# A change to a kernel

A Trainium2 kernel in Tile for eight cores. Each change is traced through the code before it is run; then its result is given, and at the end why.

## The reference

~~~python
import numpy as np
import jax
import jax.numpy as jnp
def _softmax(x, axis=-1):
    return jax.nn.softmax(x, axis=axis)
def _gelu(x):
    return jax.nn.gelu(x, approximate=True)
def _silu(x):
    return jax.nn.silu(x)
def _sigmoid(x):
    return jax.nn.sigmoid(x)
def _layernorm(x, axis=-1, eps=1e-05):
    m = jnp.mean(x, axis=axis, keepdims=True)
    v = jnp.var(x, axis=axis, keepdims=True)
    return (x - m) / jnp.sqrt(v + eps)
def _scatter_add(tgt, idx, src, axis=0):
    return tgt.at[idx].add(src)
def _segment_sum(src, seg, n):
    return jax.ops.segment_sum(src, seg, n)
kernel_name = 'mk_sandwich_d1_jaxref_r4_343e3b'
def setup_float32(seed: int=0):
    np.random.seed(seed)
    _w = jnp.asarray
    def _L0_attn_setup():
        import jax, jax.numpy as jnp
        import numpy as np
        H = 16
        G = 4
        THETA = 10000.0
        def _rope(x, cos, sin):
            x0 = x[..., ::2]
            x1 = x[..., 1::2]
            r0 = x0 * cos - x1 * sin
            r1 = x0 * sin + x1 * cos
            return jnp.stack([r0, r1], axis=-1).reshape(x.shape)
        key = jax.random.key(0)
        ks = jax.random.split(key, 5)
        B, S, D = (2, 512, 256)
        return {'x': jax.random.normal(ks[0], (B, S, D), jnp.float32), 'Wq': jax.random.normal(ks[1], (D, D), jnp.float32) * 0.02, 'Wk': jax.random.normal(ks[2], (D, D // G), jnp.float32) * 0.02, 'Wv': jax.random.normal(ks[3], (D, D // G), jnp.float32) * 0.02, 'Wo': jax.random.normal(ks[4], (D, D), jnp.float32) * 0.02}
    _L0_attn_in = _L0_attn_setup()
    def _L0_ffn_setup():
        import jax, jax.numpy as jnp
        import numpy as np
        THRESH_FACTOR = 0.7
        def ternary_quantize(w):
            delta = THRESH_FACTOR * jnp.mean(jnp.abs(w))
            return jnp.where(w > delta, 1.0, jnp.where(w < -delta, -1.0, 0.0)).astype(w.dtype)
        key = jax.random.key(0)
        k1, k2, k3 = jax.random.split(key, 3)
        B, S, D_IN, D_OUT = (8, 1024, 256, 256)
        inp = {'input': jax.random.normal(k1, (B, S, D_IN), dtype=jnp.float32), 'weight': jax.random.normal(k2, (D_OUT, D_IN), dtype=jnp.float32) * (1.0 / np.sqrt(D_IN)), 'alpha': jnp.ones((1,), dtype=jnp.float32), 'bias': jax.random.normal(k3, (D_OUT,), dtype=jnp.float32) * (1.0 / np.sqrt(D_IN))}
        return inp
    _L0_ffn_in = _L0_ffn_setup()
    _d = {'L0_attn_x': _L0_attn_in['x'], 'L0_attn_Wq': _L0_attn_in['Wq'], 'L0_attn_Wk': _L0_attn_in['Wk'], 'L0_attn_Wv': _L0_attn_in['Wv'], 'L0_attn_Wo': _L0_attn_in['Wo'], 'L0_ffn_weight': _L0_ffn_in['weight'], 'L0_ffn_alpha': _L0_ffn_in['alpha'], 'L0_ffn_bias': _L0_ffn_in['bias']}
    _x0 = _d['L0_attn_x']
    _d['L0_attn_x'] = jax.random.normal(jax.random.fold_in(jax.random.key(0), 1), (8, 1024, 256), dtype=_x0.dtype)
    del _x0
    return _d
def reference_float32(L0_attn_x, L0_attn_Wq, L0_attn_Wk, L0_attn_Wv, L0_attn_Wo, L0_ffn_weight, L0_ffn_alpha, L0_ffn_bias):
    def _L0_attn_ref(x, Wq, Wk, Wv, Wo):
        import jax, jax.numpy as jnp
        import numpy as np
        H = 16
        G = 4
        THETA = 10000.0
        def _rope(x, cos, sin):
            x0 = x[..., ::2]
            x1 = x[..., 1::2]
            r0 = x0 * cos - x1 * sin
            r1 = x0 * sin + x1 * cos
            return jnp.stack([r0, r1], axis=-1).reshape(x.shape)
        B, S, D = x.shape
        hd = D // H
        Hkv = H // G
        q = x @ Wq
        k = x @ Wk
        v = x @ Wv
        k = jnp.repeat(k.reshape(B, S, Hkv, hd), G, axis=2)
        v = jnp.repeat(v.reshape(B, S, Hkv, hd), G, axis=2)
        inv = 1.0 / THETA ** (jnp.arange(0, D, 2, dtype=jnp.float32) / D)
        ang = jnp.arange(S, dtype=jnp.float32)[:, None] * inv[None, :]
        q = _rope(q, jnp.cos(ang)[None], jnp.sin(ang)[None])
        angk = ang[:, :hd // 2]
        k = _rope(k, jnp.cos(angk)[None, :, None, :], jnp.sin(angk)[None, :, None, :])
        q = q.reshape(B, S, H, hd).transpose(0, 2, 1, 3)
        k = k.transpose(0, 2, 1, 3)
        v = v.transpose(0, 2, 1, 3)
        scores = jnp.einsum('bhqd,bhkd->bhqk', q, k) / jnp.sqrt(jnp.float32(D))
        p = jax.nn.softmax(scores, axis=-1)
        o = jnp.einsum('bhqk,bhkd->bhqd', p, v)
        o = o.transpose(0, 2, 1, 3).reshape(B, S, D)
        return o @ Wo
    def _L0_ffn_ref(input, weight, alpha, bias):
        import jax, jax.numpy as jnp
        import numpy as np
        THRESH_FACTOR = 0.7
        def ternary_quantize(w):
            delta = THRESH_FACTOR * jnp.mean(jnp.abs(w))
            return jnp.where(w > delta, 1.0, jnp.where(w < -delta, -1.0, 0.0)).astype(w.dtype)
        w_ternary = ternary_quantize(weight)
        w_eff = w_ternary * alpha
        out = jnp.einsum('bsd,od->bso', input, w_eff) + bias
        return out
    x = L0_attn_x
    x = x + _layernorm(_L0_attn_ref(_layernorm(x, axis=-1), L0_attn_Wq, L0_attn_Wk, L0_attn_Wv, L0_attn_Wo), axis=-1)
    x = x + _layernorm(_L0_ffn_ref(_layernorm(x, axis=-1), L0_ffn_weight, L0_ffn_alpha, L0_ffn_bias), axis=-1)
    return x
_drawn_inputs = setup_float32
def setup_float32(seed=0):
    import zlib
    import numpy as np
    out = dict(_drawn_inputs(seed))
    spreads = {}
    factors = {'L0_attn_Wq': 3.738, 'L0_attn_Wk': 3.697, 'L0_ffn_bias': 8.0}
    for name, (base, spread) in spreads.items():
        noise = np.random.default_rng([zlib.crc32(name.encode()), seed]).standard_normal(out[name].shape)
        drawn = base * np.exp(spread * noise) if base else spread * noise
        out[name] = jnp.asarray(drawn.astype(out[name].dtype))
    for name, factor in factors.items():
        out[name] = (out[name] * factor).astype(out[name].dtype)
    return out
def setup_inputs():
    return {k: jnp.asarray(v).astype(jnp.bfloat16) for k, v in setup_float32(0).items()}
def reference(**inputs):
    out = reference_float32(**{k: v.astype(jnp.float32) for k, v in inputs.items()})
    return jax.tree.map(lambda v: v.astype(jnp.bfloat16), out)
~~~

## The kernel

This version passes the check below.

~~~python
import numpy as np
import ml_dtypes
from concourse import mybir
B, S, D = 8, 1024, 256
H, G, HKV, HD = 16, 4, 4, 16
NT = 8
CHUNKS = [(0, 2), (2, 4), (4, 6), (6, 7), (7, 8)]
LAG = 1
AF = mybir.ActivationFunctionType
ALU = mybir.AluOpType
AX = mybir.AxisListType
def input_shard_spec():
    return {"L0_attn_x": (("core_a", "core_b", "hbm"), None, None)}
def _tables():
    inv = (1.0 / np.power(np.float32(10000.0), np.arange(0, D, 2, dtype=np.float32) / np.float32(D))).astype(np.float32)
    tok = np.arange(S).reshape(128, NT).T.reshape(-1)
    ang = (tok.astype(np.float32)[:, None] * inv[None, :]).astype(np.float32).astype(np.float64)
    cos, sin = np.cos(ang), np.sin(ang)
    sign = np.where(np.arange(HD) % 2 == 0, -1.0, 1.0)
    q = np.zeros((128, HKV, S))
    for g in range(HKV):
        for hh in range(G):
            f = (g * G + hh) * (HD // 2) + np.arange(HD) // 2
            q[hh * 32:hh * 32 + 16, g] = cos[:, f].T
            q[hh * 32 + 16:hh * 32 + 32, g] = (sin[:, f] * sign[None, :]).T
    k = np.zeros((128, S))
    f = np.arange(HD) // 2
    for g in range(HKV):
        k[g * 16:g * 16 + 16] = cos[:, f].T
        k[64 + g * 16:64 + g * 16 + 16] = (sin[:, f] * sign[None, :]).T
    rep = np.zeros((128, HKV, 128))
    for g in range(HKV):
        for c in range(128):
            rep[g * 16 + c % 16, g, c] = 1.0
            rep[64 + g * 16 + c % 16, g, c] = 1.0
    bf = ml_dtypes.bfloat16
    return q.astype(bf), k.astype(bf), rep.astype(bf), np.eye(128).astype(bf)
def kernel(tc, ins, outs):
    nc = tc.nc
    bf, f32 = mybir.dt.bfloat16, mybir.dt.float32
    qtab_np, ktab_np, rep_np, id_np = _tables()
    qtab_d = nc.inline_tensor(qtab_np, name="qtab")
    ktab_d = nc.inline_tensor(ktab_np, name="ktab")
    rep_d = nc.inline_tensor(rep_np, name="rep")
    id_d = nc.inline_tensor(id_np, name="ident")
    x_d = ins["L0_attn_x"]
    out_d = outs[0]
    groups = [list(range(8))]
    ET = mybir.EngineType
    PE, DVE, ACT, POOL = ET.PE, ET.DVE, ET.Activation, ET.Pool
    import contextlib
    with contextlib.ExitStack() as es:
        cst = es.enter_context(tc.sbuf_pool(name="cst", bufs=1))
        wk = es.enter_context(tc.sbuf_pool(name="wk", bufs=4))
        pp = es.enter_context(tc.sbuf_pool(name="pp", bufs=7))
        sp = es.enter_context(tc.psum_pool(name="sp", bufs=2))
        avp = es.enter_context(tc.psum_pool(name="avp", bufs=1))
        mp = es.enter_context(tc.psum_pool(name="mp", bufs=1))
        x_sb = cst.tile([128, NT, D], bf, name="x_sb")
        xv = x_d[0].rearrange("(p t) d -> p t d", p=128)
        ident = cst.tile([128, 128], bf, name="ident")
        wk_raw = cst.tile([128, 2, 64], bf, name="wk_raw")
        wq_raw = cst.tile([128, 2, D], bf, name="wq_raw")
        ktab = cst.tile([128, S], bf, name="ktab_sb")
        rep = cst.tile([128, HKV, 128], bf, name="rep_sb")
        qtab = cst.tile([128, HKV, S], bf, name="qtab_sb")
        wv = cst.tile([128, 2, 64], bf, name="wv")
        wo = cst.tile([128, 2, D], bf, name="wo")
        fw = cst.tile([128, 2, D], bf, name="fw")
        bias = cst.tile([128, D], bf, name="bias")
        alpha = cst.tile([128, 1], bf, name="alpha")
        warm = cst.tile([128, 1], f32, name="warm")
        eps = cst.tile([128, 1], f32, name="eps")
        nc.vector.memset(eps[:], 1e-5)
        def wview(k):
            return ins[k][:, :].rearrange("(j p) n -> p j n", p=128)
        c0 = CHUNKS[0][1] * 128
        nc.scalar.dma_start(out=wk_raw[:], in_=wview("L0_attn_Wk"))
        nc.scalar.dma_start(out=wq_raw[:], in_=wview("L0_attn_Wq"))
        nc.scalar.activation(warm[:], eps[:], AF.Sqrt)
        nc.gpsimd.dma_start(out=ident[:], in_=id_d[:])
        nc.sync.dma_start(out=x_sb[:, 0:2], in_=xv[:, 0:2])
        nc.sync.dma_start(out=x_sb[:, 2:4], in_=xv[:, 2:4])
        nc.sync.dma_start(out=ktab[:], in_=ktab_d[:])
        nc.sync.dma_start(out=rep[:], in_=rep_d[:])
        nc.sync.dma_start(out=qtab[:, 0, 0:c0], in_=qtab_d[:, 0, 0:c0])
        nc.sync.dma_start(out=x_sb[:, 4:6], in_=xv[:, 4:6])
        nc.sync.dma_start(out=x_sb[:, 6:8], in_=xv[:, 6:8])
        nc.sync.dma_start(out=wv[:], in_=wview("L0_attn_Wv"))
        nc.sync.dma_start(out=qtab[:, 1:, 0:c0], in_=qtab_d[:, 1:, 0:c0])
        nc.sync.dma_start(out=qtab[:, :, c0:], in_=qtab_d[:, :, c0:])
        nc.sync.dma_start(out=wo[:], in_=wview("L0_attn_Wo"))
        nc.sync.dma_start(out=fw[:], in_=wview("L0_ffn_weight"))
        nc.sync.dma_start(out=bias[:], in_=ins["L0_ffn_bias"][None, :].to_broadcast([128, D]))
        nc.sync.dma_start(out=alpha[:], in_=ins["L0_ffn_alpha"][None, :].to_broadcast([128, 1]))
        nhalf = cst.tile([128, 8], f32, name="nhalf")
        nc.vector.memset(nhalf[:], -0.5)
        vext = cst.tile([128, NT, HKV, 17], bf, name="vext")
        nc.vector.memset(vext[:, :, :, 16:17], 1.0)
        onesm = cst.tile([128, 128], f32, name="onesm")
        nc.vector.memset(onesm[:], 0.7 / (D * D))
        wkk = cst.tile([128, 2, 2, 64], bf, name="wkk")
        wqq = [cst.tile([128, 2, G, 2, HD], bf, name=f"wqq{g}") for g in range(HKV)]
        def stack_k():
            nc.gpsimd.tensor_copy(wkk[:, :, 0], wk_raw[:])
            for e in range(2):
                nc.gpsimd.tensor_copy(wkk[:, :, 1].rearrange("p j (c e) -> p j c e", e=2)[:, :, :, e],
                                      wk_raw[:].rearrange("p j (c e) -> p j c e", e=2)[:, :, :, 1 - e])
        def stack_q(g):
            for j in range(2):
                wq_v = wq_raw[:, j, g * 64:(g + 1) * 64].rearrange("p (h c) -> p h c", c=HD)
                nc.gpsimd.tensor_copy(wqq[g][:, j, :, 0], wq_v)
                for e in range(2):
                    nc.gpsimd.tensor_copy(wqq[g][:, j, :, 1].rearrange("p h (c e) -> p h c e", e=2)[:, :, :, e],
                                          wq_v.rearrange("p h (c e) -> p h c e", e=2)[:, :, :, 1 - e])
        xnT = cst.tile([128, 2, S], bf, name="xnT")
        krep = cst.tile([128, HKV, S], bf, name="krep")
        qrot = cst.tile([128, HKV, S], bf, name="qrot")
        def bank(big, dt, shape):
            n = int(np.prod(shape))
            per = 512 if dt == f32 else 1024
            if big == 2:
                t = avp.tile([128, per], dt, name="av")
            elif big:
                t = sp.tile([128, 3 * per], dt, name="s_ps")
            else:
                t = mp.tile([128, per], dt, name="m_ps")
            v = t[:, 0:n]
            if len(shape) == 2:
                v = v.rearrange("p (a b) -> p a b", a=shape[0])
            if len(shape) == 3:
                v = v.rearrange("p (a b c) -> p a b c", a=shape[0], b=shape[1])
            return v
        sd0 = []
        def rstd_act(mv, n, nm):
            sd = wk.tile([128, n], f32, name=f"sd{nm}")
            nc.scalar.activation(sd[:], mv[:, :, 1], AF.Sqrt, bias=eps[:, 0:1])
            sd0.append(sd)
            r = wk.tile([128, n], f32, name=f"r{nm}")
            nc.vector.reciprocal(r[:], sd[:])
            return r
        def rstd_pool(mv, n, nm):
            ve = wk.tile([128, n], f32, name=f"ve{nm}")
            nc.gpsimd.tensor_scalar(ve[:], mv[:, :, 1], 1e-5, 1.0, ALU.add, ALU.mult)
            r = wk.tile([128, n], f32, name=f"rp{nm}")
            nc.gpsimd.tensor_tensor(r[:], ve[:], nhalf[:, 0:n], ALU.pow)
            return r
        def stats(srcs, nm):
            n = len(srcs)
            st = wk.tile([128, n, 6], f32, name=f"st_{nm}")
            mv = wk.tile([128, n, 2], f32, name=f"mv_{nm}")
            for i, s in enumerate(srcs):
                nc.vector.bn_stats(st[:, i], s)
            for i, s in enumerate(srcs):
                nc.vector.bn_aggr(mv[:, i], st[:, i])
            return mv
        def q_proj(g, t0, t1, big=False):
            n = (t1 - t0) * 128
            cs = slice(t0 * 128, t1 * 128)
            q_ps = bank(big, f32, [n])
            for j in range(2):
                nc.tensor.matmul(q_ps, lhsT=wqq[g][:, j].rearrange("p h a c -> p (h a c)"),
                                 rhs=xnT[:, j, cs], start=j == 0, stop=j == 1)
            nc.vector.tensor_tensor(qrot[:, g, cs], q_ps, qtab[:, g, cs], ALU.mult)
        kp = cst.tile([128, S], bf, name="kp")
        def k_rep(g, t0, t1, act, big):
            cs = slice(t0 * 128, t1 * 128)
            kr_ps = bank(big, f32, [(t1 - t0) * 128])
            nc.tensor.matmul(kr_ps, lhsT=rep[:, g], rhs=kp[:, cs], start=True, stop=True)
            if act:
                nc.scalar.copy(krep[:, g, cs], kr_ps)
            else:
                nc.vector.tensor_copy(krep[:, g, cs], kr_ps)
        def v_proj(t0, n):
            v_ps = bank(0, f32, [n, 64])
            for i in range(n):
                t = t0 + i
                for j in range(2):
                    nc.tensor.matmul(v_ps[:, i], lhsT=xnT[:, j, t * 128:(t + 1) * 128], rhs=wv[:, j], start=j == 0, stop=j == 1)
            nc.vector.tensor_copy(vext[:, t0:t0 + n, :, 0:16], v_ps.rearrange("p t (g c) -> p t g c", g=HKV))
        xc = cst.tile([128, NT, D], f32, name="xc")
        mvs = {}
        fr = {}
        FB = {0: 1, 2: 2, 4: 0, 6: 2}
        def f_st(t0):
            st = wk.tile([128, 2, 6], f32, name=f"st_x{t0}")
            for i in range(2):
                nc.vector.bn_stats(st[:, i], x_sb[:, t0 + i])
            fr[t0] = st
        def f_ag(t0):
            mv = cst.tile([128, 2, 2], f32, name=f"mv_x{t0}")
            for i in range(2):
                nc.vector.bn_aggr(mv[:, i], fr[t0][:, i])
                mvs[t0 + i] = mv[:, i, 0:1]
            fr[t0] = rstd_act(mv, 2, f"x{t0}") if t0 == 0 else rstd_pool(mv, 2, f"x{t0}")
        def f_xn(t0):
            fr[t0] = [fr[t0]]
            for i in range(2):
                t = t0 + i
                xn = wk.tile([128, D], bf, name="xn")
                nc.vector.tensor_scalar(xn[:], x_sb[:, t], mvs[t], fr[t0][0][:, i:i + 1], ALU.subtract, ALU.mult)
                fr[t0].append(xn)
        def f_tr(t0):
            xT_ps = bank(FB[t0], bf, [2, 256])
            for i in range(2):
                for j in range(2):
                    nc.tensor.transpose(xT_ps[:, j, i * 128:(i + 1) * 128], fr[t0][1 + i][:, j * 128:(j + 1) * 128], ident[:])
            fr[t0] = xT_ps
        def f_copy(t0):
            nc.vector.tensor_copy(xnT[:, :, t0 * 128:(t0 + 2) * 128], fr[t0])
        def f_kmm(t0):
            cs = slice(t0 * 128, (t0 + 2) * 128)
            k_ps = bank(2 if t0 == 0 else FB[t0], f32, [256])
            for j in range(2):
                nc.tensor.matmul(k_ps, lhsT=wkk[:, j].rearrange("p a c -> p (a c)"), rhs=xnT[:, j, cs], start=j == 0, stop=j == 1)
            fr[t0] = k_ps
        def f_kmul(t0):
            cs = slice(t0 * 128, (t0 + 2) * 128)
            nc.vector.tensor_tensor(kp[:, cs], fr[t0], ktab[:, cs], ALU.mult)
        def k_rep2(t0, where):
            cs = slice(t0 * 128, (t0 + 2) * 128)
            kr_ps = bank(where, f32, [2, 256])
            for g in range(2):
                nc.tensor.matmul(kr_ps[:, g], lhsT=rep[:, g], rhs=kp[:, cs], start=True, stop=True)
            for g in range(2):
                nc.vector.tensor_copy(krep[:, g, cs], kr_ps[:, g])
        woc = cst.tile([128, 2, D], bf, name="woc")
        wT = cst.tile([128, 2, D], bf, name="wT")
        bc = cst.tile([128, D], f32, name="bc")
        def centre(dst, src, nm):
            n = src.shape[1]
            sm = wk.tile([128, n], f32, name=f"sm{nm}")
            nc.vector.tensor_reduce(sm[:], src, axis=AX.X, op=ALU.add)
            nc.vector.tensor_scalar(sm[:], sm[:], 1.0 / D, None, ALU.mult)
            for j in range(n):
                nc.vector.tensor_scalar(dst[:, j], src[:, j], sm[:, j:j + 1], None, ALU.subtract)
        tern = []
        def ternary():
            rs = wk.tile([128, 1], f32, name="rs")
            nc.vector.tensor_reduce(rs[:], fw[:].rearrange("p a b -> p (a b)"), axis=AX.X, op=ALU.add, apply_absolute_value=True)
            d_ps = bank(False, f32, [1])
            nc.tensor.matmul(d_ps, lhsT=onesm[:], rhs=rs[:], start=True, stop=True)
            dl = wk.tile([128, 2], f32, name="dl")
            nc.vector.tensor_copy(dl[:, 0:1], d_ps)
            nc.vector.tensor_scalar(dl[:, 1:2], d_ps, -1.0, None, ALU.mult)
            al = wk.tile([128, 1], f32, name="al")
            nc.vector.tensor_copy(al[:], alpha[:])
            ta = wk.tile([128, 2, D], bf, name="ta")
            tb = wk.tile([128, 2, D], bf, name="tb")
            nc.vector.tensor_scalar(ta[:], fw[:], dl[:, 0:1], al[:, 0:1], ALU.is_gt, ALU.mult)
            nc.vector.tensor_scalar(tb[:], fw[:], dl[:, 1:2], al[:, 0:1], ALU.is_lt, ALU.mult)
            nc.vector.tensor_tensor(ta[:], ta[:], tb[:], ALU.subtract)
            tern.append(ta)
        def ternary2():
            ta = tern[0]
            w_ps = bank(False, bf, [2, D])
            for jo in range(2):
                for ji in range(2):
                    nc.tensor.transpose(w_ps[:, ji, jo * 128:(jo + 1) * 128], ta[:, jo, ji * 128:(ji + 1) * 128], ident[:])
            wt = wk.tile([128, 2, D], bf, name="wt")
            nc.vector.tensor_copy(wt[:], w_ps)
            centre(wT, wt[:], "t")
        res = cst.tile([128, NT, D], bf, name="res")
        on = cst.tile([128, NT, D], bf, name="on")
        items = []
        group_of = {}
        for ci, (t0, t1) in enumerate(CHUNKS):
            kpb = 4 // (t1 - t0)
            gps = [(0, 1), (2, 3)] if ci == 0 else [(g,) for g in range(HKV)]
            for gp in gps:
                for k0 in range(0, NT, kpb):
                    for g in gp:
                        for h in range(G):
                            items.append((ci, g, h, list(range(k0, k0 + kpb))))
                for g in gp:
                    group_of[ci, g] = gp
        batches = [items[0:3], items[3:6], items[6:8]] + [items[i:i + 3] for i in range(8, len(items), 3)]
        live = {}
        def scores(b):
            its = batches[b]
            s_ps = sp.tile([128, 3, 512], f32, name="s_ps")
            for k in range(4):
                for i, (ci, g, h, ks) in enumerate(its):
                    t0, t1 = CHUNKS[ci]
                    n = (t1 - t0) * 128
                    if k < len(ks):
                        nc.tensor.matmul(s_ps[:, i, k * n:(k + 1) * n], lhsT=krep[32 * h:32 * h + 32, g, ks[k] * 128:(ks[k] + 1) * 128],
                                         rhs=qrot[32 * h:32 * h + 32, g, t0 * 128:t1 * 128], start=True, stop=True)
            live[b] = s_ps
        def expo(b):
            p_sb = pp.tile([128, 3, 512], bf, name="p_sb")
            m = len(batches[b])
            nc.scalar.activation(p_sb[:, 0:m], live[b][:, 0:m], AF.Exp, scale=1.0 / 16.0)
            live[b] = p_sb
        avs = {}
        def opens(b, i):
            ci, g, h, ks = batches[b][i]
            return h == 0 and ks[0] == 0 and g == group_of[ci, g][0]
        def av(b, i):
            ci, g, h, ks = batches[b][i]
            gp = group_of[ci, g]
            t0, t1 = CHUNKS[ci]
            nq = t1 - t0
            nh = G * len(gp)
            hh = (g - gp[0]) * G + h
            n = nq * 128
            if opens(b, i):
                avs[ci, gp] = avp.tile([128, 512], f32, name="av")
            avv = avs[ci, gp][:, 0:nq * nh * 17].rearrange("p (t h c) -> p t h c", t=nq, h=nh)
            for k, kt in enumerate(ks):
                for q in range(nq):
                    first = kt == 0 and hh == 0 and q == 0
                    last = kt == NT - 1 and hh == nh - 1 and q == nq - 1
                    nc.tensor.matmul(avv[:, q, hh], lhsT=live[b][:, i, k * n + q * 128:k * n + (q + 1) * 128], rhs=vext[:, kt, g],
                                     start=first, stop=last, skip_group_check=True)
            if last:
                rc = wk.tile([128, nq, nh, 1], f32, name=f"rc{nq}")
                nc.vector.reciprocal(rc[:], avv[:, :, :, 16:17])
                nc.vector.tensor_tensor(on[:, t0:t1, gp[0] * 64:(gp[-1] + 1) * 64].rearrange("p t (h c) -> p t h c", h=nh),
                                        avv[:, :, :, 0:16], rc[:].to_broadcast([128, nq, nh, 16]), ALU.mult)
        def post(t, n, big, part=None):
            rstd = rstd_act if big else rstd_pool
            st = {}
            ts = range(n)
            def s1():
                onT = wk.tile([128, n, 2, 128], bf, name=f"onT{n}")
                o_ps = bank(big, bf, [n, 2, 128])
                for i in ts:
                    for j in range(2):
                        nc.tensor.transpose(o_ps[:, i, j], on[:, t + i, j * 128:(j + 1) * 128], ident[:])
                nc.vector.tensor_copy(onT[:], o_ps)
                st["onT"] = onT
            def s2(i):
                if i == 0:
                    st["y"] = bank(big, f32, [n, D])
                y_ps = st["y"]
                for j in range(2):
                    nc.tensor.matmul(y_ps[:, i], lhsT=st["onT"][:, i, j], rhs=woc[:, j], start=j == 0, stop=j == 1)
                if i < n - 1:
                    return
                mv = stats([y_ps[:, i] for i in ts], f"y{n}")
                r = rstd(mv, n, f"y{n}")
                st["xb"] = wk.tile([128, n, D], bf, name=f"xb{n}")
                st["x1"] = wk.tile([128, n, D], f32, name=f"x1{n}")
                for i in ts:
                    nc.vector.scalar_tensor_tensor(st["xb"][:, i], y_ps[:, i], r[:, i:i + 1], xc[:, t + i], ALU.mult, ALU.add)
                for i in ts:
                    nc.vector.scalar_tensor_tensor(st["x1"][:, i], y_ps[:, i], r[:, i:i + 1], x_sb[:, t + i], ALU.mult, ALU.add)
            def s3():
                t_ps = bank(big, bf, [n, 2, 128])
                for i in ts:
                    for j in range(2):
                        nc.tensor.transpose(t_ps[:, i, j], st["xb"][:, i, j * 128:(j + 1) * 128], ident[:])
                xT = wk.tile([128, n, 2, 128], bf, name=f"xT{n}")
                nc.vector.tensor_copy(xT[:], t_ps)
                st["xT"] = xT
                mv = stats([st["xb"][:, i] for i in ts], f"w{n}")
                st["r2"] = rstd(mv, n, f"w{n}")
            def s4(i):
                if i == 0:
                    st["z"] = bank(big, f32, [n, D])
                z_ps = st["z"]
                for j in range(2):
                    nc.tensor.matmul(z_ps[:, i], lhsT=st["xT"][:, i, j], rhs=wT[:, j], start=j == 0, stop=j == 1)
                if i < n - 1:
                    return
                z = wk.tile([128, n, D], f32, name=f"z{n}")
                for i in ts:
                    nc.vector.scalar_tensor_tensor(z[:, i], z_ps[:, i], st["r2"][:, i:i + 1], bc[:], ALU.mult, ALU.add)
                mv = stats([z[:, i] for i in ts], f"z{n}")
                r = rstd(mv, n, f"z{n}")
                for i in ts:
                    nc.vector.scalar_tensor_tensor(res[:, t + i], z[:, i], r[:, i:i + 1], st["x1"][:, i], ALU.mult, ALU.add)
            return [s1] + [lambda i=i: s2(i) for i in ts] + [s3] + [lambda i=i: s4(i) for i in ts]
        lst = {}
        def last_early(t):
            o_ps = bank(0, bf, [128])
            nc.tensor.transpose(o_ps, on[:, t, 0:128], ident[:])
            lst["T"] = wk.tile([128, 2, 128], bf, name="onTl")
            nc.vector.tensor_copy(lst["T"][:, 0], o_ps)
        def rstd_sq(src, nm):
            junk = wk.tile([128, D], bf, name="junk")
            ss = wk.tile([128, 1], f32, name=f"ss{nm}")
            nc.scalar.activation(junk[:], src, AF.Square, accum_out=ss[:])
            sd = wk.tile([128, 1], f32, name=f"sl{nm}")
            nc.scalar.activation(sd[:], ss[:], AF.Sqrt, bias=eps[:, 0:1], scale=1.0 / D)
            r = wk.tile([128, 1], f32, name=f"rl{nm}")
            nc.vector.reciprocal(r[:], sd[:])
            return r
        def last_y0():
            lst["y"] = bank(1, f32, [D])
            nc.tensor.matmul(lst["y"], lhsT=lst["T"][:, 0], rhs=woc[:, 0], start=True, stop=False)
        def last(t):
            o_ps = bank(0, bf, [128])
            nc.tensor.transpose(o_ps, on[:, t, 128:256], ident[:])
            nc.vector.tensor_copy(lst["T"][:, 1], o_ps)
            y_ps = lst["y"]
            nc.tensor.matmul(y_ps, lhsT=lst["T"][:, 1], rhs=woc[:, 1], start=False, stop=True)
            r = rstd_sq(y_ps, "y")
            xb = wk.tile([128, D], bf, name="xbl")
            nc.vector.scalar_tensor_tensor(xb[:], y_ps, r[:, 0:1], xc[:, t], ALU.mult, ALU.add)
            t_ps = bank(0, bf, [2, 128])
            for j in range(2):
                nc.tensor.transpose(t_ps[:, j], xb[:, j * 128:(j + 1) * 128], ident[:])
            xT = wk.tile([128, 2, 128], bf, name="xTl")
            nc.vector.tensor_copy(xT[:], t_ps)
            r2 = rstd_sq(xb[:], "w")
            z_ps = bank(1, f32, [D])
            for j in range(2):
                nc.tensor.matmul(z_ps, lhsT=xT[:, j], rhs=wT[:, j], start=j == 0, stop=j == 1)
            x1 = wk.tile([128, D], f32, name="x1l")
            nc.vector.scalar_tensor_tensor(x1[:], y_ps, r[:, 0:1], x_sb[:, t], ALU.mult, ALU.add)
            z = wk.tile([128, D], f32, name="zl")
            nc.vector.scalar_tensor_tensor(z[:], z_ps, r2[:, 0:1], bc[:], ALU.mult, ALU.add)
            r = rstd_sq(z[:], "z")
            nc.vector.scalar_tensor_tensor(res[:, t], z[:], r[:, 0:1], x1[:], ALU.mult, ALU.add)
        def send(t0, t1):
            n = (t1 - t0) * D
            ev = cst.tile([128, 8, n], bf, name=f"ev{t0}")
            src = res[:, t0:t1].rearrange("p t d -> p (t d)")
            with tc.collective(replica_groups=groups, shared_outs=[ev[:]], sems=1) as cc:
                (recv,) = cc.sems
                inc = cc.remote_dma_broadcast_einops(ev[:], src, remote_sem=recv, repeat="R p f -> S p R f")
                cc.wait_inc(recv, inc, acquire=[ev[:]])
            ov = out_d.rearrange("r (p t) d -> p r t d", p=128)
            nc.sync.dma_start(out=ov[:, :, t0:t1], in_=ev[:].rearrange("p r (t d) -> p r t d", d=D))
        nb = len(batches)
        start_of = {}
        for b, its in enumerate(batches):
            for ci, g, h, ks in its:
                start_of.setdefault((ci, g), b)
        bg = {}
        def at(b, fn):
            bg.setdefault(min(max(b, 0), nb - 1), []).append(fn)
        for i, fn in enumerate([
            lambda: q_proj(2, 0, 2), lambda: k_rep(2, 0, 4, False, False), lambda: k_rep(2, 4, 8, False, False),
            lambda: q_proj(3, 0, 2), lambda: k_rep(3, 0, 4, False, False), lambda: k_rep(3, 4, 8, False, False),
            lambda: q_proj(0, 2, 4), lambda: q_proj(1, 2, 4), ternary, lambda: q_proj(2, 2, 4), lambda: q_proj(3, 2, 4), ternary2,
        ]):
            at(6 + i + (i > 8), fn)
        at(9, lambda: centre(woc, wo[:], "o"))
        at(11, lambda: centre(bc[:, None], bias[:, None], "b"))
        qs = [(g, t0) for t0 in (4, 6) for g in range(HKV)]
        for i, (g, t0) in enumerate(qs):
            at(start_of[1 + i // 4, 0] + (1, 2, 3, 15)[i % 4], lambda g=g, t0=t0: q_proj(g, t0, t0 + 2))
        for ci in range(len(CHUNKS) - 1):
            t0, t1 = CHUNKS[ci]
            n = t1 - t0
            b0 = start_of[ci + 1, 0] + LAG + n
            offs = (0, 1, 2, 5, 7, 8, 11) if n == 2 else (0, 1, 4, 5, 7)
            for off, s in zip(offs, post(t0, n, False)):
                at(b0 + off, s)
            at(b0 + offs[-1], lambda t0=t0, t1=t1: send(t0, t1))
        tl = CHUNKS[-1][0]
        at(nb - 2, lambda: last_early(tl))
        with tc.manual_schedule(engines={PE}):
            with tc.manual_schedule(engines={DVE, ACT, POOL}):
                stack_k()
                stack_q(0)
                f_st(0)
                f_ag(0)
                nc.scalar.activation(warm[:], sd0[0][:, 0:1], AF.Exp)
                f_xn(0)
                f_tr(0)
                f_st(2)
                f_ag(2)
                stack_q(1)
                f_copy(0)
                f_kmm(0)
                f_kmul(0)
                q_proj(0, 0, 2)
                k_rep(0, 0, 2, True, True)
                f_xn(2)
                k_rep(1, 0, 2, False, True)
                q_proj(1, 0, 2)
                f_st(4)
                scores(0)
                expo(0)
                f_tr(2)
                scores(1)
                expo(1)
                f_copy(2)
                f_ag(4)
                f_kmm(2)
                f_st(6)
                scores(2)
                expo(2)
                f_kmul(2)
                f_ag(6)
                f_xn(4)
                k_rep2(2, 2)
                f_tr(4)
                scores(3)
                expo(3)
                f_copy(4)
                f_kmm(4)
                f_xn(6)
                scores(4)
                expo(4)
                f_tr(6)
                f_kmul(4)
                k_rep2(4, 0)
                f_copy(6)
                f_kmm(6)
                scores(5)
                expo(5)
                f_kmul(6)
                v_proj(0, 4)
                k_rep2(6, 2)
                v_proj(4, 4)
                for g in range(2, HKV):
                    stack_q(g)
            tc.no_sync_barrier()
            for t in range(NT):
                nc.gpsimd.tensor_scalar(xc[:, t], x_sb[:, t], mvs[t], 1.0, ALU.subtract, ALU.mult)
            queue = []
            done_av = 0
            for b in range(5, nb):
                if b < nb - 1:
                    scores(b + 1)
                if b > 5:
                    expo(b)
                if b == nb - 1:
                    nc.scalar.activation(warm[:], live[b][:, 0, 0:1], AF.Sqrt)
                while done_av <= b - LAG:
                    queue += [(done_av, i) for i in range(len(batches[done_av]))]
                    done_av += 1
                npop = 0
                while queue:
                    qb, qi = queue[0]
                    if (opens(qb, qi) and qb == b - LAG and 0 < qb) or npop >= 5:
                        break
                    queue.pop(0)
                    npop += 1
                    av(qb, qi)
                for fn in bg.get(b, []):
                    fn()
            last_y0()
            queue += [(nb - 1, i) for i in range(len(batches[nb - 1]))]
            for qb, qi in queue:
                av(qb, qi)
            last(tl)
        send(tl, tl + 1)
~~~

## The check

Each version is built for the chip and then run in the instruction-level simulator with its race detector on. The run must end, and the outputs must be finite and agree with the reference within bounds. A version can fail by a data race, a semaphore race, a deadlock, NaN or inf, wrong values, a read of memory that it has not written, or a refusal by the build. The simulator fills memory that was never written with NaN and refuses most reads of bytes that still belong to an earlier tile. Tile gives a tile its slot at its first write; tiles of one tag take their slots in the order in which the code first writes them, while other ready work may be reordered; a deadlock over slots is found when the kernel is built. The race detector takes semaphore waits and drains, with what follows from them, as order. Queue order serves between TensorE's matmuls and transposes, except in the row-tile case below; on another engine it does not order a compute instruction's write after an earlier compute instruction's read, whatever the distance. It also counts as data races, when nothing orders them, two engines on one PSUM bank and 32-partition quadrant, reads included; two matmuls from different row tiles of one tiling mode into one bank and quadrant; and two Pool instructions in which different Q7 cores both read or both write the same 16 partitions, the cores being counted from each operand's start partition. A wait on an engine's compute instruction covers its earlier compute instructions. Most reads of SBUF or PSUM bytes last written under another tensor's name are refused, padding included.

## Change 1, to the kernel above

~~~diff
--- before.py
+++ after.py
@@ -52,7 +52,7 @@
     with contextlib.ExitStack() as es:
         cst = es.enter_context(tc.sbuf_pool(name="cst", bufs=1))
         wk = es.enter_context(tc.sbuf_pool(name="wk", bufs=4))
-        pp = es.enter_context(tc.sbuf_pool(name="pp", bufs=7))
+        pp = es.enter_context(tc.sbuf_pool(name="pp", bufs=8))
         sp = es.enter_context(tc.psum_pool(name="sp", bufs=2))
         avp = es.enter_context(tc.psum_pool(name="avp", bufs=1))
         mp = es.enter_context(tc.psum_pool(name="mp", bufs=1))
@@ -433,8 +433,8 @@
         def at(b, fn):
             bg.setdefault(min(max(b, 0), nb - 1), []).append(fn)
         for i, fn in enumerate([
-            lambda: q_proj(2, 0, 2), lambda: k_rep(2, 0, 4, False, False), lambda: k_rep(2, 4, 8, False, False),
-            lambda: q_proj(3, 0, 2), lambda: k_rep(3, 0, 4, False, False), lambda: k_rep(3, 4, 8, False, False),
+            lambda: q_proj(2, 0, 2), lambda: k_rep(2, 0, 4, False, False), lambda: q_proj(3, 0, 2),
+            lambda: k_rep(3, 0, 4, False, False), lambda: k_rep(2, 4, 8, False, False), lambda: k_rep(3, 4, 8, False, False),
             lambda: q_proj(0, 2, 4), lambda: q_proj(1, 2, 4), ternary, lambda: q_proj(2, 2, 4), lambda: q_proj(3, 2, 4), ternary2,
         ]):
             at(6 + i + (i > 8), fn)
@@ -442,11 +442,11 @@
         at(11, lambda: centre(bc[:, None], bias[:, None], "b"))
         qs = [(g, t0) for t0 in (4, 6) for g in range(HKV)]
         for i, (g, t0) in enumerate(qs):
-            at(start_of[1 + i // 4, 0] + (1, 2, 3, 15)[i % 4], lambda g=g, t0=t0: q_proj(g, t0, t0 + 2))
+            at(start_of[1 + i // 4, 0] + (0, 1, 2, 15)[i % 4], lambda g=g, t0=t0: q_proj(g, t0, t0 + 2))
         for ci in range(len(CHUNKS) - 1):
             t0, t1 = CHUNKS[ci]
             n = t1 - t0
-            b0 = start_of[ci + 1, 0] + LAG + n
+            b0 = start_of[ci + 1, 0] + 3
             offs = (0, 1, 2, 5, 7, 8, 11) if n == 2 else (0, 1, 4, 5, 7)
             for off, s in zip(offs, post(t0, n, False)):
                 at(b0 + off, s)
@@ -497,13 +497,15 @@
                 f_xn(6)
                 scores(4)
                 expo(4)
-                f_tr(6)
                 f_kmul(4)
                 k_rep2(4, 0)
+                f_tr(6)
+                scores(5)
+                expo(5)
                 f_copy(6)
                 f_kmm(6)
-                scores(5)
-                expo(5)
+                scores(6)
+                expo(6)
                 f_kmul(6)
                 v_proj(0, 4)
                 k_rep2(6, 2)
@@ -515,10 +517,10 @@
                 nc.gpsimd.tensor_scalar(xc[:, t], x_sb[:, t], mvs[t], 1.0, ALU.subtract, ALU.mult)
             queue = []
             done_av = 0
-            for b in range(5, nb):
+            for b in range(6, nb):
                 if b < nb - 1:
                     scores(b + 1)
-                if b > 5:
+                if b > 6:
                     expo(b)
                 if b == nb - 1:
                     nc.scalar.activation(warm[:], live[b][:, 0, 0:1], AF.Sqrt)
@@ -528,7 +530,8 @@
                 npop = 0
                 while queue:
                     qb, qi = queue[0]
-                    if (opens(qb, qi) and qb == b - LAG and 0 < qb) or npop >= 5:
+                    wide = CHUNKS[batches[qb][qi][0]][1] - CHUNKS[batches[qb][qi][0]][0]
+                    if (opens(qb, qi) and qb > b - LAG - wide and 0 < qb < nb - 4) or npop >= (3 if b in bg else 5):
                         break
                     queue.pop(0)
                     npop += 1
~~~

### Trace

1. The diff, in order:
 - `pp` goes from 7 to 8 slots: one more `p_sb` of 3·512·2 = 3072 bytes.
 - Background list: `q_proj(3,0,2)` moves from b=9 to 8, `k_rep(3,0,4)` from 10 to 9, and `k_rep(2,4,8)` from 8 to 10. These touch the `m_ps` bank, `qrot` and `krep`.
 - Later `q_proj` offsets change from (1,2,3,15) to (0,1,2,15).
 - `b0` becomes `start_of[ci+1,0] + 3`: unchanged for n=2, one later for n=1. It times `post`, which reads `on`.
 - Prologue: `f_tr(6)` moves after `k_rep2(4, 0)`, `scores(5)`/`expo(5)` move up, and `scores(6)`/`expo(6)` are added. Tags `s_ps`, `av`, `m_ps`, `p_sb`.
 - The loop starts at 6, with `expo` only for b > 6.
 - The pop rule gets a new hold on opening items, and the limit becomes `3 if b in bg else 5`. It decides when `av` writes the `av` bank and `on`.

2. Does the extra `p_sb` fit?
 - `cst` adds up to about 98.9 thousand bytes, of which the `ev` tiles take 32768, and `xc`, `qtab`, `krep` and `qrot` 8192 each.
 - `wk`, per slot: 7168 for the n=2 post tiles, 3584 for n=1, 4096 for `last`, 3072 for `ta`/`tb`/`wt`, 512 for `xn`, and near 2000 of small tiles. Four slots make about 81 thousand.
 - `pp` is 8·3072 = 24576.
 - The sum is near 205 thousand. The Trainium skill's SBUF page gives about 208 KiB usable on trn2, which is 212992, so roughly 8 KB remain. It fits.

3. Items. Chunk 0 has 2 group pairs × 4 values of k0 × 2 g × 4 h = 64 items, 0 to 63. Chunks 1 and 2 have 64 each, and chunks 3 and 4 have 32 each: 256 in all. Batches 0 to 2 hold 3, 3 and 2 items; batch 3+j starts at item 8+3j. So nb = 86. Item 64 is in batch 21 (62, 63, 64), which gives `start_of[1,0]` = 21. Likewise chunk 2 starts at batch 43, chunk 3 at 64 and chunk 4 at 75.

4. Does a moved `k_rep` or `q_proj` come after its reader?
 - `scores(11)` is issued at b=10 with items 32–34 (g=2, k-tiles 0,1). `q_proj(2,0,2)` runs at 6 and `k_rep(2,0,4)` at 7.
 - `scores(12)`, at b=11, includes g=3, which is written at 8 and 9.
 - k-tiles 4,5 first appear in item 48, batch 16, issued at b=15. `k_rep(2,4,8)` runs at 10 and `k_rep(3,4,8)` at 11.
 - The `t0=4` queries of g=0 are made at 21 and read from batch 43 on.
 Every write is traced before its read.

5. Prologue. `scores(5)` holds items 14–16. Item 16 is g=0 with k-tiles 4,5, written by `k_rep2(4, 0)`, which now stands just above it. `scores(6)` holds items 17–19, the same tiles. In bank `av` the order is `k_rep2(2, 2)`, `f_tr(6)`, `f_kmm(6)`, `k_rep2(6, 2)`, and each copy out precedes the next tile on DVE. `scores(6)` needs the slot that `expo(4)` frees, and `expo(4)` is earlier on ACT. `f_tr(6)` needs `f_xn(6)`, which precedes `f_kmul(4)` on DVE. No cycle.

6. Can the `p_sb` slots lock? `expo(b)` needs `av` of batch b−8 finished, and `scores(b+2)` on PE needs `expo(b)`. So the backlog after iteration b must lie within batches b−7..b−1, about 21 items. At b=6 the queue gets batches 0–5, 17 items. Three pops leave 14, and each later background trip adds 3 and removes 3, so it stays at 14 until b=14. That is within the bound for these trips.

7. Does the slower popping still finish chunk 0 before its `post`? The first `post` call is placed by `at(b0 + off, s)` with b0 = 21+3 = 24 and off = 0. `for fn in bg.get(b, [])` runs after that trip's pops. The keys of `bg` come from `at(6 + i + (i > 8), fn)`: 6 to 14, then 16, 17, 18. The entries at 9 and 11 add no key. The `q_proj` calls with `t0=4` give 21, 22, 23 and 36. `post` of chunk 0 gives 24, 25, 26, 29, 31, 32, with its send at 35. So 15, 19 and 20 are free trips.

8. Pops by hand:
 - b=6..14: nine trips of 3, total 27.
 - b=15: 5, total 32.
 - b=16: the head is item 32, an opening one, with qb=11. The test `qb > b - LAG - wide` is 11 > 16−1−2 = 13, which is false, so nothing holds. b=16..18: 9, total 41.
 - b=19, 20: 10, total 51.
 - b=21, 22, 23, 24: 12, total 63.
 After the pops of b=24, items 0 to 62 are done. Item 63 (chunk 0, g=3, h=3, k-tiles 6,7) is still queued.

9. What does item 63 carry? In `av`, `last = kt == NT - 1 and hh == nh - 1 and q == nq - 1`. With gp (2,3), nh=8, so hh=7 and kt=7 belong to item 63 only. Only then are `rc` and `on[:, t0:t1, gp[0] * 64:(gp[-1] + 1) * 64]` written, that is `on[:, 0:2, 128:256]`. No other line writes those columns.

10. At b=24 `s1` runs `nc.tensor.transpose(o_ps[:, i, j], on[:, t + i, j * 128:(j + 1) * 128], ident[:])` with t=0. For j=1 it reads `on[:, 0:2, 128:256]`, which is traced as written only at b=25. Tile takes dependencies in the order traced, so the later write waits for this read rather than the reverse. The accesses are therefore ordered, and it is no race. `on` is in `cst` with one slot and its own name, and pair (0,1) wrote columns 0:128 earlier, so the tile has its place. The upper columns are simply never written before the read, and hold the NaN fill.

11. Where no check stops it, the NaN passes through `onT`, the `y_ps` matmul, the layernorm statistics and `x1` into `res`, for tokens of tiles 0 and 1. Nothing masks it. Later chunks cannot cure it, since `s1` of chunk 0 runs once.

12. Forecast: the slots, the moved projections and the prologue close. The deciding fault is the pop limit of 3, which leaves item 63 in the queue by one when `post` of chunk 0 starts. It follows from trace order alone, so it happens on every schedule. The unwritten half of `on` is NaN-filled, so NaN should appear at the first transposes of chunk 0; naming it an unwritten read is the near alternative.

Verdict before the run: it produces NaN or inf (chance of passing: 4 in 100).

### Result

The version produced NaN or inf.

~~~text
concourse.bass_interp.WorkerFailure: Worker process crashed during simulation: 1 (exit code 1), 2 (exit code 1), 3 (exit code 1), 4 (exit code 1), 5 (exit code 1), 6 (exit code 1), 7 (exit code 1), 8 (exit code 1)
Worker 1 raised bass_rust.NonfiniteError: m_ps_924 has 32768 nan elements, 50%
(The other workers' errors are in this exception's `raised`, and on stderr.)
~~~

## Trying a fix

Steps 8 to 10 found it: item 63 stays queued at b=24. In `m_ps_924`, `s1` transposes 2·2·128 columns on 128 partitions, 65536 elements; its j=1 half, from unwritten `on[:, 0:2, 128:256]`, is the 32768 NaN elements, 50%. The post must start after item 63.

~~~diff
--- before.py
+++ after.py
@@ -447,5 +447,5 @@
             t0, t1 = CHUNKS[ci]
             n = t1 - t0
-            b0 = start_of[ci + 1, 0] + 3
+            b0 = start_of[ci + 1, 0] + 2 + n
             offs = (0, 1, 2, 5, 7, 8, 11) if n == 2 else (0, 1, 4, 5, 7)
             for off, s in zip(offs, post(t0, n, False)):
~~~

Two-tile posts start at 25, 47 and 68; the one-tile post stays at 78. Trip 24 becomes free and pops five, reaching 65 items. Recounted, chunks 1, 2 and 3 finish at 43, 65 and 75, and item 239 precedes `last_early` at 84. The backlog peaks at 14 of 21. No other `m_ps` user falls inside a split post. The remaining risk is another fault hidden behind the first NaN. Chance of passing: 90 in 100.

The patched version passed the check.

The run confirms that chunk 0's post, begun at b=25, reads a written `on`; the patched version was not run on a chip. The patch cures the fault. It gives up one trip of early start for each two-tile post and send, though chunks 1 and 2 drain at 43 and 65, before 46 and 67, without it. The posts remain pinned to trip numbers. Mending the pop limit, or placing `post` on completion of `on`, would be other cures.

## Why change 1 failed

The rule comes from the code: Tile orders accesses as they are traced, and `post` is placed by a fixed trip number, not by completion of `on`. A reader traced before its writer gets no wait for it.

In the passing kernel a flat limit of 5 keeps the queue current, so item 63 is popped at b=22, before `s1` at 24.

A chip would be harmed too: those columns hold leftover SBUF bytes, which flow into `res` for tiles 0 and 1 (not run).

The trace in hindsight. The forecast was right, by the real cause. Steps 7 to 10 decided it: the busy trips, the pop total of 63, item 63 as sole writer of the upper columns, and their read at b=24. Recounted: 64 items in chunk 0, nb = 86, starts 21, 43, 64 and 75, queue 17 at b=6 and 14 after it; all hold.

The first result settles the doubt of step 12 between NaN and a refused read: the simulator reported NaN. It also shows that the build accepted the SBUF sum of step 2. The NaN path of step 11 beyond the transposes was not run.

The patched version ran to the end with the larger `pp`, the moved projections, the new prologue and the limit of 3 in place, so the later chunks and slots hold with them as well.

To carry over. When a change throttles how fast queued work is emitted, recount by trip whether the last writer of a buffer is still traced before a consumer pinned to a fixed trip number. Count every key that triggers the throttle, the consumer's own trips included.
